# A change to a kernel

A Trainium2 kernel in Tile for eight cores. Each change is traced through the code before it is run; then its result is given, and at the end why.

## The inputs

From the reference program:

~~~python
kernel_name = 'mk_decoder_preln_d1_seqx_r8_8033e1'
~~~

The reference program's inputs, by name, type and shape, before any split over the cores:

~~~text
x: bfloat16 [8, 256, 128]
ctx_1024: bfloat16 [8, 1601, 128]
fside_BxS2_0: bfloat16 [8, 1601]
L0_attn_WQ_w: bfloat16 [128, 128]
L0_attn_WQ_b: bfloat16 [128]
L0_attn_WK_w: bfloat16 [128, 128]
L0_attn_WK_b: bfloat16 [128]
L0_attn_WV_w: bfloat16 [128, 128]
L0_attn_WV_b: bfloat16 [128]
L0_attn_Wo_w: bfloat16 [128, 128]
L0_attn_Wo_b: bfloat16 [128]
L0_xattn_wq: bfloat16 [128, 128]
L0_xattn_bq: bfloat16 [128]
L0_xattn_wk: bfloat16 [128, 128]
L0_xattn_bk: bfloat16 [128]
L0_xattn_wv: bfloat16 [128, 128]
L0_xattn_bv: bfloat16 [128]
L0_xattn_wo: bfloat16 [128, 128]
L0_xattn_bo: bfloat16 [128]
L0_ffn_gate_w: bfloat16 [8, 128]
L0_ffn_w_gate: bfloat16 [8, 128, 256]
L0_ffn_w_up: bfloat16 [8, 128, 256]
L0_ffn_w_down: bfloat16 [8, 256, 128]
~~~

## The kernel

This version passes the check below.

~~~python
import numpy as np
import ml_dtypes
from concourse import mybir, bass
BF = mybir.dt.bfloat16
F16 = mybir.dt.float16
F32 = mybir.dt.float32
ENG = mybir.EngineType
ALU = mybir.AluOpType
ACT = mybir.ActivationFunctionType
SCALE = float(1.0 / np.sqrt(8.0))
SHIFT = 24.0
NEG = -60000.0
B8 = ("core_a", "core_b", "hbm")
def input_shard_spec():
    return {
        "x": (B8, None, None),
        "ctx_1024": (B8, None, None),
        "fside_BxS2_0": (B8, None),
    }
def _tables():
    d = np.arange(128)
    j = d % 8
    perm = np.zeros((128, 128), np.float32)
    for e in range(128):
        if e % 8 < 4:
            perm[e + 4, e] = -1.0
        else:
            perm[e - 4, e] = 1.0
    eye = np.eye(128, dtype=np.float32)
    freq = 1.0 / 10000.0 ** (2.0 * np.arange(4) / 8.0)
    ang = freq[j % 4][:, None] * np.arange(256)[None, :]
    rowm = (d // 32)[:, None] == np.arange(4)[None, :]
    f32 = np.concatenate([np.cos(ang), np.sin(ang), rowm], 1).astype(np.float32)
    mask = np.where(d[:, None] > d[None, :], NEG, 0.0)
    hm = ((d // 8) % 4)[:, None, None] == np.arange(4)[None, :, None]
    hm = np.broadcast_to(hm, (128, 4, 128)).reshape(128, 512)
    hind = (d // 8)[:, None] == np.arange(16)[None, :]
    bm = d[:, None] == np.arange(16)[None, :]
    f16 = np.concatenate([eye, perm, mask, hm, hind, bm], 1).astype(np.float16)
    return f32, f16, eye.astype(ml_dtypes.bfloat16)
def kernel(tc, ins, outs):
    nc = tc.nc
    out = outs[0]
    V, S, T, G = nc.vector, nc.scalar, nc.tensor, nc.gpsimd
    t32, t16, tbf = _tables()
    d32 = nc.inline_tensor(t32, name="kt32")
    d16 = nc.inline_tensor(t16, name="kt16")
    dbf = nc.inline_tensor(tbf, name="ktbf")
    with (
        tc.sbuf_pool(name="const", bufs=1) as cp,
        tc.sbuf_pool(name="work", bufs=2) as wp,
        tc.sbuf_pool(name="pp", bufs=6) as pp,
        tc.psum_pool(name="ps", bufs=1) as ps,
    ):
        def big():
            return ps.tile([128, 1024], F32, name="big", tag="big", bufs=3)
        def small():
            return ps.tile([128, 512], F32, name="misc", tag="misc", bufs=1)
        def new_acc():
            return ps.tile([128, 512], F32, name="acc", tag="acc", bufs=1)
        ctxm = tc.manual_schedule(engines={ENG.PE, ENG.Activation, ENG.DVE, ENG.Pool, ENG.SP})
        ctxm.__enter__()
        def load(name, src, shape, eng=None, dt=BF):
            t = cp.tile(shape, dt, name=name)
            (eng or nc.sync).dma_start(out=t[:], in_=src)
            return t
        def row(n):
            return ins[n][:].rearrange("(o p) -> o p", o=1)
        def tl(name, shape, dt=F32):
            return cp.tile(shape, dt, name=name)
        tiny = tl("tiny", [128, 2])
        V.memset(tiny[:], 0.0)
        zt = tl("zt", [128, 512], F16)
        G.memset(zt[:], 0.0)
        nhalf = tl("nhalf", [128, 1])
        G.memset(nhalf[:], -0.5)
        S.activation(tiny[:, 1:2], tiny[:, 0:1], ACT.Exp)
        x_sb = tl("x_sb", [128, 2, 128], BF)
        xin = ins["x"][0].rearrange("(c p) d -> p c d", p=128)
        nc.sync.dma_start(out=x_sb[:, 0, :], in_=xin[:, 0, :])
        tb = tl("tb", [128, t16.shape[1]], F16)
        nc.sync.dma_start(out=tb[:, 0:256], in_=d16[:, 0:256])
        WK = load("WK", ins["L0_attn_WK_w"][:, :], [128, 128])
        WQ = load("WQ", ins["L0_attn_WQ_w"][:, :], [128, 128])
        nc.sync.dma_start(out=x_sb[:, 1, :], in_=xin[:, 1, :])
        vecA = tl("vecA", [2, 128], BF)
        nc.sync.dma_start(out=vecA[0:1, :], in_=row("L0_attn_WQ_b"))
        nc.sync.dma_start(out=vecA[1:2, :], in_=row("L0_attn_WK_b"))
        cs = load("cs", d32[:, :], [128, 516], dt=F32)
        WV = load("WV", ins["L0_attn_WV_w"][:, :], [128, 128])
        nc.sync.dma_start(out=tb[:, 256:], in_=d16[:, 256:])
        ctx = ins["ctx_1024"][0]
        ctxn = tl("ctxn", [128, 13, 128], BF)
        nc.sync.dma_start(out=ctxn[:, 0:12, :], in_=ctx[0:1536, :].rearrange("(p t) d -> p t d", t=12))
        IB = load("IB", dbf[:, :], [128, 128])
        vecB = tl("vecB", [4, 128], BF)
        for i, n in enumerate(["L0_attn_WV_b", "L0_xattn_bk", "L0_xattn_bq", "L0_xattn_bv"]):
            nc.sync.dma_start(out=vecB[i : i + 1, :], in_=row(n))
        Wo = load("Wo", ins["L0_attn_Wo_w"][:, :], [128, 128])
        ro1 = load("ro1", row("L0_attn_Wo_b"), [1, 128])
        wk = load("wk", ins["L0_xattn_wk"][:, :], [128, 128])
        wv = load("wv", ins["L0_xattn_wv"][:, :], [128, 128])
        wq = load("wq", ins["L0_xattn_wq"][:, :], [128, 128])
        wo = load("wo", ins["L0_xattn_wo"][:, :], [128, 128])
        ro2 = load("ro2", row("L0_xattn_bo"), [1, 128])
        nc.sync.dma_start(out=ctxn[0:65, 12, :], in_=ctx[1536:1601, :])
        gw = load("gw", ins["L0_ffn_gate_w"][:, :], [8, 128])
        wg = load("wg", ins["L0_ffn_w_gate"].rearrange("e d f -> d e f"), [128, 8, 256])
        wu = load("wu", ins["L0_ffn_w_up"].rearrange("e d f -> d e f"), [128, 8, 256])
        wd = load("wd", ins["L0_ffn_w_down"].rearrange("e (p t) d -> p e t d", t=2), [128, 8, 2, 128])
        I16, PERM, MASK = tb[:, 0:128], tb[:, 128:256], tb[:, 256:384]
        HM3 = tb[:, 384:896].rearrange("p (i q) -> p i q", i=4)
        HIND, BM = tb[:, 896:912], tb[:, 912:928]
        COS, SIN, ROWM = cs[:, 0:256], cs[:, 256:512], cs[:, 512:516]
        def warm(n, cols=512):
            p = big()
            for _ in range(n):
                T.matmul(out=p[:, 0:cols], lhsT=zt[:, 0:128], rhs=zt[:, 0:cols], start=True, stop=True, skip_group_check=True)
        warm(9)
        wl = tl("wl", [128, 14], BF)
        fs = ins["fside_BxS2_0"]
        G.dma_start(out=wl[:, 0:12], in_=fs[0, 0:1536].rearrange("(p t) -> p t", t=12))
        G.dma_start(out=wl[0:64, 12:13], in_=fs[0, 1536:1600].rearrange("(p o) -> p o", o=1))
        etile = tl("etile", [128, 8])
        G.memset(etile[:], float(np.e))
        vself = tl("vself", [128, 2, 16, 10], F16)
        V.memset(vself[:, :, :, 8:10], 1.0)
        nshift = tl("nshift", [128, 1])
        V.memset(nshift[:], -SHIFT)
        ones = tl("ones", [128, 128], BF)
        V.memset(ones[:], 1.0)
        KP = tl("KP", [128, 2, 128], BF)
        K13 = tl("K13", [128, 128], BF)
        VP = tl("VP", [128, 8, 2, 9], BF)
        def ln_stats(src, tag):
            mv = wp.tile([128, 2], F32, name="mv" + tag, tag="mv", bufs=3)
            st = wp.tile([128, 6], F32, name="st" + tag, tag="st")
            V.bn_stats(out=st[:], in_=src)
            V.bn_aggr(out=mv[:], in_=st[:])
            r = wp.tile([128, 1], F32, name="r" + tag, tag="r", bufs=3)
            V.tensor_scalar(out=r[:], in0=mv[:, 1:2], scalar1=1e-5, scalar2=None, op0=ALU.add)
            r2 = wp.tile([128, 1], F32, name="r2" + tag, tag="r2", bufs=3)
            G.tensor_tensor(out=r2[:], in0=r[:], in1=nhalf[:], op=ALU.pow)
            return mv, r2
        def ln_apply(src, mv, r2, tag):
            xn = wp.tile([128, 128], F16, name="xn" + tag, tag="xn")
            V.tensor_scalar(out=xn[:], in0=src, scalar1=mv[:, 0:1], scalar2=r2[:], op0=ALU.subtract, op1=ALU.mult)
            return xn
        def transpose_to(dst, src, eng=None):
            p = ps.tile([128, 128], F16, name="tp", tag="misc", bufs=1)
            T.transpose(out=p[:], in_=src, identity=I16)
            if eng is S:
                S.copy(out=dst, in_=p[:])
            else:
                V.tensor_copy(out=dst, in_=p[:])
        WT = tl("WT", [128, 640], BF)
        xnT = tl("xnT", [128, 256], F16)
        bqk = tl("bqk", [128, 2], BF)
        colB = tl("colB", [128, 4])
        ln = [None, None]
        ln[0] = ln_stats(x_sb[:, 0, :], "a0")
        wt = big()
        T.matmul(out=wt[:, 0:256], lhsT=WK[:], rhs=tb[:, 0:256], start=True, stop=True)
        T.matmul(out=wt[:, 256:512], lhsT=WQ[:], rhs=tb[:, 0:256], start=True, stop=True)
        S.copy(out=WT[:, 0:512], in_=wt[:, 0:512])
        ln[1] = ln_stats(x_sb[:, 1, :], "a1")
        m = small()
        T.matmul(out=m[:, 0:2], lhsT=vecA[0:2, :], rhs=I16[0:2, 0:2], start=True, stop=True)
        xn = [None, None]
        xn[0] = ln_apply(x_sb[:, 0, :], *ln[0], "a0")
        V.tensor_copy(out=bqk[:], in_=m[:, 0:2])
        prs = [None, None]
        def qkv_T(c):
            transpose_to(xnT[:, c * 128 : (c + 1) * 128], xn[c][:])
        def qkv_bias(c):
            pr = prs[c] = big()
            for i, (mat, b) in enumerate([(I16, 1), (I16, 0), (PERM, 1), (PERM, 0)]):
                o = (i // 2) * 512 + (i % 2) * 128
                T.matmul(out=pr[:, o : o + 128], lhsT=mat, rhs=bqk[:, b : b + 1].to_broadcast([128, 128]), start=i % 2 == 0, stop=False, skip_group_check=True)
        def qkv_proj(c):
            pr = prs[c]
            cc = slice(c * 128, (c + 1) * 128)
            for i, w in enumerate([0, 2, 1, 3]):
                o = (i // 2) * 512 + (i % 2) * 128
                T.matmul(out=pr[:, o : o + 128], lhsT=WT[:, w * 128 : (w + 1) * 128], rhs=xnT[:, cc], start=False, stop=True, skip_group_check=True)
        rope = tl("rope", [128, 2, 2, 128], F16)
        Qc = [tl(f"qc{c}", [128, 4, 128], F16) for c in range(2)]
        def qkv_rope(c):
            cc = slice(c * 128, (c + 1) * 128)
            pr = prs[c]
            ta = wp.tile([128, 2, 128], F32, name="ta")
            tb2 = wp.tile([128, 2, 128], F32, name="tb2")
            cb = COS[:, cc].unsqueeze(1).to_broadcast([128, 2, 128])
            sb = SIN[:, cc].unsqueeze(1).to_broadcast([128, 2, 128])
            V.tensor_tensor(out=ta[:], in0=pr[:, 0:256].rearrange("p (i q) -> p i q", i=2), in1=cb, op=ALU.mult)
            V.tensor_tensor(out=tb2[:], in0=pr[:, 512:768].rearrange("p (i q) -> p i q", i=2), in1=sb, op=ALU.mult)
            V.tensor_tensor(out=rope[:, c], in0=ta[:], in1=tb2[:], op=ALU.add)
            V.tensor_tensor(out=Qc[c][:], in0=rope[:, c, 1, :].unsqueeze(1).to_broadcast([128, 4, 128]), in1=HM3, op=ALU.mult)
        def qkv_v(c):
            vp = small()
            T.matmul(out=vp[:, 0:128], lhsT=xnT[:, c * 128 : (c + 1) * 128], rhs=WT[:, 512:640], start=True, stop=True)
            S.copy(out=vself[:, c, :, 0:8], in_=vp[:, 0:128].rearrange("p (h j) -> p h j", h=16))
        def s_mask(sc):
            for u in range(2):
                T.matmul(out=sc[:, u * 512 : (u + 1) * 512], lhsT=I16, rhs=MASK.unsqueeze(1).to_broadcast([128, 4, 128]), start=True, stop=False)
        def s_scores(sc, c, kt, half):
            for u in range(2):
                r = slice(64 * half + 32 * u, 64 * half + 32 * u + 32)
                T.matmul(out=sc[:, u * 512 : (u + 1) * 512], lhsT=rope[r, kt, 0, :], rhs=Qc[c][r].rearrange("p i q -> p (i q)"), start=kt != c, stop=True)
        def s_exp(sc):
            P = pp.tile([128, 1024], BF, name="P", tag="P")
            S.activation(P[:], sc[:], ACT.Exp, scale=SCALE, bias=nshift[:])
            return P
        def s_av(acc, P, kt, half, first):
            for hh in range(8):
                h = half * 8 + hh
                T.matmul(out=acc[:, h * 10 : h * 10 + 10], lhsT=P[:, hh * 128 : (hh + 1) * 128], rhs=vself[:, kt, h, :], start=first and hh == 0, stop=True, skip_group_check=True)
        xb = tl("xb", [128, 2, 128])
        bo2 = tl("bo2", [128, 128])
        WoT = tl("WoT", [128, 128], BF)
        x1 = tl("x1", [128, 2, 128])
        x2 = tl("x2", [128, 2, 128])
        xb2 = tl("xb2", [128, 2, 128])
        y = tl("y", [128, 2, 128], BF)
        QX = [tl(f"qx{c}", [128, 4, 128], F16) for c in range(2)]
        QU = [tl(f"qu{c}", [128, 128], F16) for c in range(2)]
        okt = tl("okt", [128, 4, 2, 16])
        def fin(acc, w, base, wT, dst, tag, k):
            st = {}
            def f1():
                r = wp.tile([128, 16], F32, name="rc" + tag, tag="rc")
                a3 = acc[:, 0 : 16 * w].rearrange("p (h j) -> p h j", h=16)
                V.reciprocal(out=r[:], in_=a3[:, :, 8])
                at = st["at"] = wp.tile([128, 16, 8], F16, name="at" + tag, tag="at")
                V.tensor_tensor(out=at[:], in0=a3[:, :, 0:8], in1=r[:].unsqueeze(2).to_broadcast([128, 16, 8]), op=ALU.mult)
                st["r"] = r
            def f2():
                st["aT"] = wp.tile([128, 128], F16, name="aT" + tag, tag="aT")
                transpose_to(st["aT"][:], st["at"][:].rearrange("p h j -> p (h j)"))
            def f3():
                o = small()
                T.matmul(out=o[:, 0:128], lhsT=st["aT"][:], rhs=wT, start=True, stop=True)
                V.tensor_tensor(out=dst, in0=base, in1=o[:, 0:128], op=ALU.add)
            return [f1, f2, f3]
        def to_q(c):
            st = {}
            def q1():
                st["ln"] = ln_stats(x1[:, c, :], f"b{c}")
            def q2():
                st["xn"] = ln_apply(x1[:, c, :], *st["ln"], f"b{c}")
            def xb_():
                G.tensor_tensor(out=xb2[:, c, :], in0=x1[:, c, :], in1=bo2[:], op=ALU.add)
            def q3():
                st["xT"] = wp.tile([128, 128], F16, name="x1T", tag="x1T")
                transpose_to(st["xT"][:], st["xn"][:])
            def q4():
                q = small()
                T.matmul(out=q[:, 0:128], lhsT=wq[:], rhs=st["xT"][:], start=True, stop=True)
                V.tensor_scalar(out=QU[c][:], in0=q[:, 0:128], scalar1=colB[:, 2:3], scalar2=None, op0=ALU.add)
                V.tensor_tensor(out=QX[c][:], in0=QU[c][:].unsqueeze(1).to_broadcast([128, 4, 128]), in1=HM3, op=ALU.mult)
            return [q1, q2, q3, q4, xb_]
        ctxT = tl("ctxT", [128, 14, 128], BF)
        KTr = tl("KTr", [128, 14, 128], BF)
        KTM = tl("KTM", [128, 4, 1536], BF)
        VX = tl("VX", [128, 12, 16, 9], BF)
        V13 = tl("V13", [128, 16, 9], BF)
        wf = tl("wf", [128, 14])
        gwT = tl("gwT", [128, 8], BF)
        def kv(b, ev=None):
            cT = ctxT[:, b * 4 : b * 4 + 4, :].rearrange("p t k -> p (t k)")
            kr = KTr[:, b * 4 : b * 4 + 4, :].rearrange("p t k -> p (t k)")
            def k1():
                p = ps.tile([128, 4, 128], BF, name="ctp", tag="misc", bufs=1)
                for t in range(4):
                    T.transpose(out=p[:, t, :], in_=ctxn[:, b * 4 + t, :], identity=IB[:])
                (S.copy if ev is S else V.tensor_copy)(out=ctxT[:, b * 4 : b * 4 + 4, :], in_=p[:])
            def k2():
                p = small()
                T.matmul(out=p[:], lhsT=wk[:], rhs=cT, start=True, stop=True)
                if ev is S:
                    S.activation(kr, p[:], ACT.Identity, bias=colB[:, 1:2])
                else:
                    V.tensor_scalar(out=kr, in0=p[:], scalar1=colB[:, 1:2], scalar2=None, op0=ALU.add)
            def km(g, eng):
                def f():
                    o = KTM[:, g, b * 512 : (b + 1) * 512]
                    if eng is V:
                        V.tensor_scalar(out=o, in0=kr, scalar1=ROWM[:, g : g + 1], scalar2=None, op0=ALU.mult)
                    else:
                        G.tensor_scalar(out=o, in0=kr, scalar1=ROWM[:, g : g + 1], scalar2=1.0, op0=ALU.mult, op1=ALU.mult)
                return f
            def k3():
                p = small()
                for t in range(4):
                    T.matmul(out=p[:, t * 128 : (t + 1) * 128], lhsT=ctxT[:, b * 4 + t, :], rhs=wv[:], start=True, stop=True, skip_group_check=True)
                V.tensor_tensor(
                    out=VX[:, b * 4 : b * 4 + 4, :, 0:8], in0=p[:].rearrange("p (t h j) -> p t h j", t=4, h=16),
                    in1=wf[:, b * 4 : b * 4 + 4].unsqueeze(2).unsqueeze(3).to_broadcast([128, 4, 16, 8]), op=ALU.mult,
                )
            return k1, k2, km, k3
        def kv_tail():
            st = {}
            def t1():
                p = ps.tile([128, 128], BF, name="ctp2", tag="misc", bufs=1)
                T.transpose(out=p[:, 0:65], in_=ctxn[0:65, 12, :], identity=IB[0:65, 0:65])
                V.tensor_copy(out=ctxT[:, 12, :].rearrange("p (s k) -> p s k", s=2), in_=p[:, 0:64].unsqueeze(1).to_broadcast([128, 2, 64]))
                V.tensor_copy(out=ctxT[:, 13, :], in_=p[:, 64:65].to_broadcast([128, 128]))
            def t2():
                p = small()
                T.matmul(out=p[:, 0:65], lhsT=wk[:], rhs=ctxT[:, 12:14, :].rearrange("p t k -> p (t k)")[:, 64:129], start=True, stop=True)
                V.tensor_scalar(out=KTr[:, 12, 0:65], in0=p[:, 0:65], scalar1=colB[:, 1:2], scalar2=None, op0=ALU.add)
                for pr_ in range(2):
                    for s_ in range(2):
                        g = pr_ + 2 * s_
                        G.tensor_copy(out=KP[32 * g : 32 * g + 32, pr_, 64 * s_ : 64 * s_ + 64], in_=KTr[32 * g : 32 * g + 32, 12, 0:64])
                V.tensor_scalar(out=K13[:, 0:16], in0=HIND, scalar1=KTr[:, 12, 64:65], scalar2=None, op0=ALU.mult)
            def t3():
                p = small()
                for t in (12, 13):
                    T.matmul(out=p[:, (t - 12) * 128 : (t - 11) * 128], lhsT=ctxT[:, t, :], rhs=wv[:], start=True, stop=True, skip_group_check=True)
                T.matmul(out=p[:, 256:264], lhsT=gw[:], rhs=I16[0:8, 0:8], start=True, stop=True, skip_group_check=True)
                p3 = p[:, 0:256].rearrange("p (t h j) -> p t h j", t=2, h=16)
                V.tensor_scalar(out=VP[0:64, :, 0, 0:8], in0=p3[0:64, 0, 0:8, :], scalar1=wf[0:64, 12:13], scalar2=None, op0=ALU.mult)
                V.tensor_scalar(out=VP[64:128, :, 1, 0:8], in0=p3[64:128, 0, 8:16, :], scalar1=wf[64:128, 12:13], scalar2=None, op0=ALU.mult)
                V.scalar_tensor_tensor(out=V13[:, :, 0:8], in0=p3[:, 1, :, :], scalar=wf[:, 13:14], in1=BM.unsqueeze(2).to_broadcast([128, 16, 8]), op0=ALU.mult, op1=ALU.mult)
                V.tensor_copy(out=gwT[:], in_=p[:, 256:264])
            return [t1, t2, t3]
        G.dma_start(out=wl[64:128, 12:13], in_=fs[0, 1536:1600].rearrange("(p o) -> p o", o=1))
        G.dma_start(out=wl[:, 13:14], in_=fs[0:1, 1600:1601].to_broadcast([128, 1]))
        G.memset(KP[:], 0.0)
        G.memset(K13[:], 0.0)
        G.memset(VP[:], 0.0)
        qkv_bias(0)
        qkv_T(0)
        T.matmul(out=wt[:, 512:640], lhsT=WV[:], rhs=I16, start=True, stop=True, skip_group_check=True)
        S.copy(out=WT[:, 512:640], in_=wt[:, 512:640])
        qkv_proj(0)
        xn[1] = ln_apply(x_sb[:, 1, :], *ln[1], "a1")
        qkv_rope(0)
        sc0 = [big(), big()]
        s_mask(sc0[0])
        s_mask(sc0[1])
        qkv_T(1)
        for h in range(2):
            s_scores(sc0[h], 0, 0, h)
        qkv_v(0)
        P0 = [s_exp(sc0[h]) for h in range(2)]
        qkv_bias(1)
        qkv_proj(1)
        qkv_rope(1)
        m = small()
        T.matmul(out=m[:, 0:128], lhsT=Wo[:], rhs=I16, start=True, stop=True)
        V.tensor_copy(out=WoT[:], in_=m[:, 0:128])
        m = small()
        T.matmul(out=m[:, 0:4], lhsT=vecB[0:4, :], rhs=I16[0:4, 0:4], start=True, stop=True)
        V.tensor_copy(out=colB[:], in_=m[:, 0:4])
        V.tensor_scalar(out=wf[:], in0=wl[:], scalar1=1e-20, scalar2=None, op0=ALU.add)
        bvr = tl("bvr", [128, 2, 128], BF)
        G.tensor_tensor(out=bvr[:, 0, :], in0=ones[:], in1=colB[:, 0:1].to_broadcast([128, 128]), op=ALU.mult)
        acc = new_acc()
        s1 = [(0, 0), (0, 1), (1, 0), (1, 1)]
        sc1 = [None] * 4
        P1 = [None] * 4
        def sc_emit(i):
            kt, h = s1[i]
            sc1[i] = big()
            if kt == 1:
                s_mask(sc1[i])
            s_scores(sc1[i], 1, kt, h)
        sc_emit(0)
        s_av(acc, P0[0], 0, 0, True)
        m = small()
        T.matmul(out=m[:, 0:128], lhsT=ones[0:1, :], rhs=ro1[:], start=True, stop=False)
        T.matmul(out=m[:, 0:128], lhsT=bvr[:, 0, :], rhs=WoT[:], start=False, stop=True)
        V.tensor_tensor(out=xb[:], in0=x_sb[:], in1=m[:, 0:128].unsqueeze(1).to_broadcast([128, 2, 128]), op=ALU.add)
        sc_emit(1)
        s_av(acc, P0[1], 0, 1, False)
        P1[0] = s_exp(sc1[0])
        f0 = fin(acc, 10, xb[:, 0, :], WoT[:], x1[:, 0, :], "s0", 0)
        f0[0]()
        sc_emit(2)
        f0[1]()
        P1[1] = s_exp(sc1[1])
        f0[2]()
        qkv_v(1)
        kb0 = kv(0, S)
        G.tensor_tensor(out=bvr[:, 1, :], in0=ones[:], in1=colB[:, 3:4].to_broadcast([128, 128]), op=ALU.mult)
        q0 = to_q(0)
        q0[0]()
        m = small()
        T.matmul(out=m[:, 0:128], lhsT=ones[0:1, :], rhs=ro2[:], start=True, stop=False)
        T.matmul(out=m[:, 0:128], lhsT=bvr[:, 1, :], rhs=wo[:], start=False, stop=True)
        S.copy(out=bo2[:], in_=m[:, 0:128])
        kb0[0]()
        P1[2] = s_exp(sc1[2])
        sc_emit(3)
        q0[1]()
        q0[2]()
        kb0[1]()
        P1[3] = s_exp(sc1[3])
        q0[3]()
        kb0[2](0, V)()
        kb0[2](1, V)()
        kb0[2](2, G)()
        kb0[2](3, G)()
        kb0[3]()
        G.tensor_copy(out=VX[:, :, :, 8], in_=wf[:, 0:12].unsqueeze(2).to_broadcast([128, 12, 16]))
        G.tensor_copy(out=VP[0:64, :, 0, 8], in_=wf[0:64, 12:13].to_broadcast([64, 8]))
        G.tensor_copy(out=VP[64:128, :, 1, 8], in_=wf[64:128, 12:13].to_broadcast([64, 8]))
        q0[4]()
        V.tensor_scalar(out=V13[:, :, 8], in0=BM, scalar1=wf[:, 13:14], scalar2=None, op0=ALU.mult)
        acc = new_acc()
        for i, (kt, h) in enumerate(s1):
            s_av(acc, P1[i], kt, h, i == 0)
        f1 = fin(acc, 10, xb[:, 1, :], WoT[:], x1[:, 1, :], "s1", 1)
        f1[0]()
        accs = [None, None]
        a_first = [True, True]
        def grp_scores(c, lhs):
            q = QX[c][:].rearrange("p i q -> p (i q)")
            sc = big()
            for u in range(2):
                T.matmul(out=sc[:, u * 512 : (u + 1) * 512], lhsT=lhs[u], rhs=q, start=True, stop=True)
            return sc
        def item(c, kind, t=0, half=0):
            if kind == "g":
                lhs = [KTM[:, 2 * half + u, t * 128 : (t + 1) * 128] for u in range(2)]
            else:
                lhs = [KP[:, 0, :], KP[:, 1, :]]
            return (c, kind, t, half, lhs)
        def av(it, P):
            c, kind, t, half, _ = it
            if accs[c] is None:
                accs[c] = new_acc()
            acc = accs[c]
            if kind == "g":
                for hh in range(8):
                    h = half * 8 + hh
                    T.matmul(out=acc[:, h * 9 : h * 9 + 9], lhsT=P[:, hh * 128 : (hh + 1) * 128], rhs=VX[:, t, h, :], start=a_first[c], stop=True, skip_group_check=True)
                    a_first[c] = False
            else:
                a4 = acc[:, 0:144].rearrange("p (s h j) -> p h s j", s=2, h=8)
                for h in range(8):
                    T.matmul(out=a4[:, h, :, :], lhsT=P[:, h * 128 : (h + 1) * 128], rhs=VP[:, h, :, :], start=False, stop=True, skip_group_check=True)
        def odd(c):
            def f():
                sc = small()
                T.matmul(out=sc[:, 0:128], lhsT=K13[:], rhs=QU[c][:], start=True, stop=True)
                P = wp.tile([128, 128], BF, name="P13", tag="P13")
                S.activation(P[:], sc[:, 0:128], ACT.Exp, scale=SCALE)
                odd.P = P
            def g():
                T.matmul(out=accs[c][:, 0:144], lhsT=odd.P[:], rhs=V13[:].rearrange("p h j -> p (h j)"), start=False, stop=True, skip_group_check=True)
            return [f, g]
        def ffn_pieces(c, last):
            st = {}
            def prep1():
                st["ln"] = ln_stats(x2[:, c, :], f"c{c}")
            def prep2():
                st["xn"] = ln_apply(x2[:, c, :], *st["ln"], f"c{c}")
            def prep3():
                xT = st["xT"] = wp.tile([128, 128], F16, name="x3T", tag="x3T")
                transpose_to(xT[:], st["xn"][:])
                st["hT"] = wp.tile([128, 16, 128], BF, name="hT", tag="hT")
                st["th"] = {}
                st["gu"] = {}
            def route1():
                p = small()
                T.matmul(out=p[:, 0:8], lhsT=st["xT"][:], rhs=gwT[:], start=True, stop=True)
                lg = st["lg"] = wp.tile([128, 8], F32, name="lg", tag="lg")
                V.tensor_copy(out=lg[:], in_=p[:, 0:8])
                m8 = st["m8"] = wp.tile([128, 8], F32, name="m8", tag="m8")
                V.max(out=m8[:], in_=lg[:])
                z = wp.tile([128, 8], F32, name="z", tag="z")
                V.tensor_scalar(out=z[:], in0=lg[:], scalar1=m8[:, 0:1], scalar2=None, op0=ALU.subtract)
                ex = st["ex"] = wp.tile([128, 8], F32, name="ex", tag="ex")
                G.tensor_tensor(out=ex[:], in0=etile[:], in1=z[:], op=ALU.pow)
            def route2():
                Z = wp.tile([128, 1], F32, name="Z", tag="Z")
                V.reduce_sum(out=Z[:], in_=st["ex"][:], axis=mybir.AxisListType.X)
                cw = st["cw"] = wp.tile([128, 8], F32, name="cw", tag="cw")
                sm = wp.tile([128, 1], F32, name="sm", tag="sm")
                V.scalar_tensor_tensor(out=cw[:], in0=st["lg"][:], scalar=st["m8"][:, 1:2], in1=st["ex"][:], op0=ALU.is_ge, op1=ALU.mult, accum_out=sm[:])
                V.scalar_tensor_tensor(out=sm[:], in0=Z[:], scalar=1e-20, in1=sm[:], op0=ALU.mult, op1=ALU.add)
                rs = wp.tile([128, 1], F32, name="rs", tag="rs")
                V.reciprocal(out=rs[:], in_=sm[:])
                V.tensor_scalar(out=cw[:], in0=cw[:], scalar1=rs[:], scalar2=1.0 if last else 0.5, op0=ALU.mult, op1=ALU.mult)
            def mm(qd):
                def f():
                    gu = st["gu"][qd] = big()
                    for k in range(4):
                        e, fh = (qd * 4 + k) // 2, k % 2
                        T.matmul(out=gu[:, k * 128 : (k + 1) * 128], lhsT=wg[:, e, fh::2], rhs=st["xT"][:], start=True, stop=True, skip_group_check=True)
                    for k in range(4):
                        e, fh = (qd * 4 + k) // 2, k % 2
                        T.matmul(out=gu[:, 512 + k * 128 : 512 + (k + 1) * 128], lhsT=wu[:, e, fh::2], rhs=st["xT"][:], start=True, stop=True, skip_group_check=True)
                return f
            def act(qd):
                def f():
                    th = st["th"][qd] = wp.tile([128, 512], F32, name="th", tag="th", bufs=4)
                    if last:
                        S.activation(th[:], st["gu"][qd][:, 0:512], ACT.Silu)
                    else:
                        S.activation(th[:], st["gu"][qd][:, 0:512], ACT.Tanh, scale=0.5)
                return f
            def mul(qd):
                def f():
                    th, gu = st["th"][qd], st["gu"][qd]
                    if not last:
                        V.scalar_tensor_tensor(out=th[:], in0=th[:], scalar=1.0, in1=gu[:, 0:512], op0=ALU.add, op1=ALU.mult)
                    V.tensor_tensor(out=st["hT"][:, qd * 4 : qd * 4 + 4, :].rearrange("p k q -> p (k q)"), in0=th[:], in1=gu[:, 512:1024], op=ALU.mult)
                return f
            def down(qd):
                def f():
                    yo = ps.tile([128, 512], F32, name="yo", tag=("misc", "acc")[qd % 2 if last else 0], bufs=1)
                    for e2 in range(2):
                        e = qd * 2 + e2
                        for fh in range(2):
                            T.matmul(out=yo[:, e2 * 128 : (e2 + 1) * 128], lhsT=st["hT"][:, e * 2 + fh, :], rhs=wd[:, e, fh, :], start=fh == 0, stop=fh == 1, skip_group_check=True)
                    st["yo", qd] = yo
                return f
            def comb(qd):
                def f():
                    yo = st["yo", qd]
                    for e2 in range(2):
                        e = qd * 2 + e2
                        cur = st.get(("c", e2), x2[:, c, :] if e2 == 0 else None)
                        dst = wp.tile([128, 128], F32, name="ya", tag=f"ya{e2}")[:]
                        if cur is None:
                            V.tensor_scalar(out=dst, in0=yo[:, e2 * 128 : (e2 + 1) * 128], scalar1=st["cw"][:, e : e + 1], scalar2=None, op0=ALU.mult)
                        else:
                            V.scalar_tensor_tensor(out=dst, in0=yo[:, e2 * 128 : (e2 + 1) * 128], scalar=st["cw"][:, e : e + 1], in1=cur, op0=ALU.mult, op1=ALU.add)
                        st["c", e2] = dst
                    if qd == 3:
                        V.tensor_tensor(out=y[:, c, :], in0=st["c", 0], in1=st["c", 1], op=ALU.add)
                return f
            return prep1, prep2, prep3, route1, route2, mm, act, mul, down, comb
        def seq(*fs_):
            def f():
                for g in fs_:
                    g()
            return f
        items = []
        hooks = {}
        for c in range(2):
            base = len(items)
            its = [item(c, "g", t, h) for t in range(12) for h in range(2)]
            its.insert(20, item(c, "p"))
            items += its
            o = odd(c)
            hooks.setdefault(base + 21, []).append(o[0])
            hooks.setdefault(base + 22, []).append(o[1])
        def hook(i, *f):
            hooks.setdefault(i, []).extend(f)
        q1 = to_q(1)
        kb1, kb2 = kv(1), kv(2)
        hook(0, f1[1])
        hook(1, f1[2], q1[0])
        hook(2, kb1[0], q1[1])
        hook(3, kb1[1])
        hook(4, kb1[2](0, V), kb1[2](1, V), kb1[2](2, G), kb1[2](3, G), kb1[3])
        hook(6, q1[2])
        hook(7, q1[3], q1[4])
        hook(9, kb2[0])
        hook(10, kb2[1])
        hook(11, kb2[2](0, V), kb2[2](1, V), kb2[2](2, G), kb2[2](3, G), kb2[3])
        for i, f in enumerate(kv_tail()):
            hook(13 + i, f)
        n = len(items)
        B = n // 2
        prep1, prep2, prep3, route1, route2, mm, act, mul, down, comb = ffn_pieces(0, False)
        def x0fin():
            x0 = fin(accs[0], 9, xb2[:, 0, :], wo[:], x2[:, 0, :], "x0", 2)
            hook(B, x0[1])
            hook(B + 1, x0[2], prep1)
            hook(B + 2, prep2)
            x0[0]()
        hook(B - 1, x0fin)
        hook(B + 3, prep3)
        hook(B + 4, route1)
        hook(B + 5, route2)
        for qd in range(4):
            b = B + 6 + 4 * qd
            hook(b, mm(qd), act(qd))
            hook(b + 1, mul(qd))
            hook(b + 2, down(qd), comb(qd))
        scs = {}
        scs[0] = grp_scores(0, items[0][4])
        scs[1] = grp_scores(0, items[1][4])
        for i in range(n):
            it = items[i]
            P = pp.tile([128, 1024], BF, name="P", tag="P")
            S.activation(P[:], scs.pop(i)[:], ACT.Exp, scale=SCALE)
            if i + 2 < n:
                scs[i + 2] = grp_scores(items[i + 2][0], items[i + 2][4])
            av(it, P)
            for f in hooks.get(i, []):
                f()
        xf = fin(accs[1], 9, xb2[:, 1, :], wo[:], x2[:, 1, :], "x1", 3)
        S.activation(tiny[:, 1:2], tiny[:, 0:1], ACT.Silu)
        for f in xf:
            f()
        prep1, prep2, prep3, route1, route2, mm, act, mul, down, comb = ffn_pieces(1, True)
        prep1()
        prep2()
        prep3()
        mm(0)()
        act(0)()
        route1()
        mm(1)()
        act(1)()
        mul(0)()
        mm(2)()
        act(2)()
        mul(1)()
        down(0)()
        mm(3)()
        act(3)()
        down(1)()
        mul(2)()
        route2()
        comb(0)()
        down(2)()
        mul(3)()
        comb(1)()
        down(3)()
        comb(2)()
        comb(3)()
        ctxm.__exit__(None, None, None)
        every = tl("every", [128, 8, 2, 128], BF)
        with tc.collective(replica_groups=[list(range(8))], shared_outs=[every[:]], sems=1) as cc:
            (recv,) = cc.sems
            cc.remote_dma_broadcast_einops(every[:], y[:], remote_sem=recv, repeat="R p c f -> S p R c f")
            cc.wait_inc(recv, 16, acquire=[every[:]])
        nc.sync.dma_start(out=out[:, :, :].rearrange("r (c p) f -> p r c f", p=128), in_=every[:])
~~~

## The check

Each version is built for the chip and then run in the instruction-level simulator with its race detector on. The run must end, and the outputs must be finite and agree with the reference within bounds. A version can fail by a data race, a semaphore race, a deadlock, NaN or inf, wrong values, a read of memory that it has not written, or a refusal by the build. The simulator fills memory that was never written with NaN and refuses most reads of bytes that still belong to an earlier tile. Tile gives a tile its slot at its first write; tiles of one tag take their slots in the order in which the code first writes them, while other ready work may be reordered; a deadlock over slots is found when the kernel is built.

## Change 1, to the kernel above

~~~diff
--- before.py
+++ after.py
@@ -80,27 +80,27 @@
         nc.sync.dma_start(out=x_sb[:, 0, :], in_=xin[:, 0, :])
         tb = tl("tb", [128, t16.shape[1]], F16)
         nc.sync.dma_start(out=tb[:, 0:256], in_=d16[:, 0:256])
+        vecA = tl("vecA", [2, 128], BF)
+        G.dma_start(out=vecA[0:1, :], in_=row("L0_attn_WQ_b"))
+        G.dma_start(out=vecA[1:2, :], in_=row("L0_attn_WK_b"))
         WK = load("WK", ins["L0_attn_WK_w"][:, :], [128, 128])
         WQ = load("WQ", ins["L0_attn_WQ_w"][:, :], [128, 128])
+        cs = load("cs", d32[:, :], [128, 516], dt=F32)
         nc.sync.dma_start(out=x_sb[:, 1, :], in_=xin[:, 1, :])
-        vecA = tl("vecA", [2, 128], BF)
-        nc.sync.dma_start(out=vecA[0:1, :], in_=row("L0_attn_WQ_b"))
-        nc.sync.dma_start(out=vecA[1:2, :], in_=row("L0_attn_WK_b"))
-        cs = load("cs", d32[:, :], [128, 516], dt=F32)
+        nc.sync.dma_start(out=tb[:, 256:], in_=d16[:, 256:])
         WV = load("WV", ins["L0_attn_WV_w"][:, :], [128, 128])
-        nc.sync.dma_start(out=tb[:, 256:], in_=d16[:, 256:])
         ctx = ins["ctx_1024"][0]
         ctxn = tl("ctxn", [128, 13, 128], BF)
         nc.sync.dma_start(out=ctxn[:, 0:12, :], in_=ctx[0:1536, :].rearrange("(p t) d -> p t d", t=12))
         IB = load("IB", dbf[:, :], [128, 128])
+        wk = load("wk", ins["L0_xattn_wk"][:, :], [128, 128])
         vecB = tl("vecB", [4, 128], BF)
         for i, n in enumerate(["L0_attn_WV_b", "L0_xattn_bk", "L0_xattn_bq", "L0_xattn_bv"]):
             nc.sync.dma_start(out=vecB[i : i + 1, :], in_=row(n))
         Wo = load("Wo", ins["L0_attn_Wo_w"][:, :], [128, 128])
         ro1 = load("ro1", row("L0_attn_Wo_b"), [1, 128])
-        wk = load("wk", ins["L0_xattn_wk"][:, :], [128, 128])
+        wq = load("wq", ins["L0_xattn_wq"][:, :], [128, 128])
         wv = load("wv", ins["L0_xattn_wv"][:, :], [128, 128])
-        wq = load("wq", ins["L0_xattn_wq"][:, :], [128, 128])
         wo = load("wo", ins["L0_xattn_wo"][:, :], [128, 128])
         ro2 = load("ro2", row("L0_xattn_bo"), [1, 128])
         nc.sync.dma_start(out=ctxn[0:65, 12, :], in_=ctx[1536:1601, :])
@@ -116,7 +116,7 @@
             p = big()
             for _ in range(n):
                 T.matmul(out=p[:, 0:cols], lhsT=zt[:, 0:128], rhs=zt[:, 0:cols], start=True, stop=True, skip_group_check=True)
-        warm(9)
+        warm(5)
         wl = tl("wl", [128, 14], BF)
         fs = ins["fside_BxS2_0"]
         G.dma_start(out=wl[:, 0:12], in_=fs[0, 0:1536].rearrange("(p t) -> p t", t=12))
@@ -137,10 +137,9 @@
             st = wp.tile([128, 6], F32, name="st" + tag, tag="st")
             V.bn_stats(out=st[:], in_=src)
             V.bn_aggr(out=mv[:], in_=st[:])
-            r = wp.tile([128, 1], F32, name="r" + tag, tag="r", bufs=3)
-            V.tensor_scalar(out=r[:], in0=mv[:, 1:2], scalar1=1e-5, scalar2=None, op0=ALU.add)
             r2 = wp.tile([128, 1], F32, name="r2" + tag, tag="r2", bufs=3)
-            G.tensor_tensor(out=r2[:], in0=r[:], in1=nhalf[:], op=ALU.pow)
+            V.tensor_scalar(out=mv[:, 1:2], in0=mv[:, 1:2], scalar1=1e-5, scalar2=None, op0=ALU.add)
+            G.tensor_tensor(out=r2[:], in0=mv[:, 1:2], in1=nhalf[:], op=ALU.pow)
             return mv, r2
         def ln_apply(src, mv, r2, tag):
             xn = wp.tile([128, 128], F16, name="xn" + tag, tag="xn")
@@ -163,7 +162,6 @@
         T.matmul(out=wt[:, 0:256], lhsT=WK[:], rhs=tb[:, 0:256], start=True, stop=True)
         T.matmul(out=wt[:, 256:512], lhsT=WQ[:], rhs=tb[:, 0:256], start=True, stop=True)
         S.copy(out=WT[:, 0:512], in_=wt[:, 0:512])
-        ln[1] = ln_stats(x_sb[:, 1, :], "a1")
         m = small()
         T.matmul(out=m[:, 0:2], lhsT=vecA[0:2, :], rhs=I16[0:2, 0:2], start=True, stop=True)
         xn = [None, None]
@@ -330,31 +328,30 @@
         G.memset(KP[:], 0.0)
         G.memset(K13[:], 0.0)
         G.memset(VP[:], 0.0)
+        qkv_T(0)
         qkv_bias(0)
-        qkv_T(0)
-        T.matmul(out=wt[:, 512:640], lhsT=WV[:], rhs=I16, start=True, stop=True, skip_group_check=True)
-        S.copy(out=WT[:, 512:640], in_=wt[:, 512:640])
         qkv_proj(0)
-        xn[1] = ln_apply(x_sb[:, 1, :], *ln[1], "a1")
+        ln[1] = ln_stats(x_sb[:, 1, :], "a1")
         qkv_rope(0)
         sc0 = [big(), big()]
         s_mask(sc0[0])
         s_mask(sc0[1])
-        qkv_T(1)
+        T.matmul(out=wt[:, 512:640], lhsT=WV[:], rhs=I16, start=True, stop=True, skip_group_check=True)
+        S.copy(out=WT[:, 512:640], in_=wt[:, 512:640])
         for h in range(2):
             s_scores(sc0[h], 0, 0, h)
-        qkv_v(0)
         P0 = [s_exp(sc0[h]) for h in range(2)]
+        xn[1] = ln_apply(x_sb[:, 1, :], *ln[1], "a1")
+        qkv_T(1)
+        vp = small()
+        T.matmul(out=vp[:, 0:128], lhsT=xnT[:, 0:128], rhs=WT[:, 512:640], start=True, stop=True)
+        V.tensor_copy(out=vself[:, 0, :, 0:8], in_=vp[:, 0:128].rearrange("p (h j) -> p h j", h=16))
         qkv_bias(1)
         qkv_proj(1)
         qkv_rope(1)
         m = small()
-        T.matmul(out=m[:, 0:128], lhsT=Wo[:], rhs=I16, start=True, stop=True)
-        V.tensor_copy(out=WoT[:], in_=m[:, 0:128])
-        m = small()
         T.matmul(out=m[:, 0:4], lhsT=vecB[0:4, :], rhs=I16[0:4, 0:4], start=True, stop=True)
         V.tensor_copy(out=colB[:], in_=m[:, 0:4])
-        V.tensor_scalar(out=wf[:], in0=wl[:], scalar1=1e-20, scalar2=None, op0=ALU.add)
         bvr = tl("bvr", [128, 2, 128], BF)
         G.tensor_tensor(out=bvr[:, 0, :], in0=ones[:], in1=colB[:, 0:1].to_broadcast([128, 128]), op=ALU.mult)
         acc = new_acc()
@@ -367,52 +364,60 @@
             if kt == 1:
                 s_mask(sc1[i])
             s_scores(sc1[i], 1, kt, h)
+        kb0 = kv(0)
+        m = small()
+        T.matmul(out=m[:, 0:128], lhsT=Wo[:], rhs=I16, start=True, stop=True)
+        V.tensor_copy(out=WoT[:], in_=m[:, 0:128])
         sc_emit(0)
         s_av(acc, P0[0], 0, 0, True)
+        kb0[0]()
+        sc_emit(1)
+        s_av(acc, P0[1], 0, 1, False)
+        f0 = fin(acc, 10, xb[:, 0, :], WoT[:], x1[:, 0, :], "s0", 0)
+        f0[0]()
+        P1[0] = s_exp(sc1[0])
+        P1[1] = s_exp(sc1[1])
         m = small()
         T.matmul(out=m[:, 0:128], lhsT=ones[0:1, :], rhs=ro1[:], start=True, stop=False)
         T.matmul(out=m[:, 0:128], lhsT=bvr[:, 0, :], rhs=WoT[:], start=False, stop=True)
         V.tensor_tensor(out=xb[:], in0=x_sb[:], in1=m[:, 0:128].unsqueeze(1).to_broadcast([128, 2, 128]), op=ALU.add)
-        sc_emit(1)
-        s_av(acc, P0[1], 0, 1, False)
-        P1[0] = s_exp(sc1[0])
-        f0 = fin(acc, 10, xb[:, 0, :], WoT[:], x1[:, 0, :], "s0", 0)
-        f0[0]()
+        f0[1]()
         sc_emit(2)
-        f0[1]()
-        P1[1] = s_exp(sc1[1])
         f0[2]()
-        qkv_v(1)
-        kb0 = kv(0, S)
-        G.tensor_tensor(out=bvr[:, 1, :], in0=ones[:], in1=colB[:, 3:4].to_broadcast([128, 128]), op=ALU.mult)
         q0 = to_q(0)
         q0[0]()
-        m = small()
-        T.matmul(out=m[:, 0:128], lhsT=ones[0:1, :], rhs=ro2[:], start=True, stop=False)
-        T.matmul(out=m[:, 0:128], lhsT=bvr[:, 1, :], rhs=wo[:], start=False, stop=True)
-        S.copy(out=bo2[:], in_=m[:, 0:128])
-        kb0[0]()
         P1[2] = s_exp(sc1[2])
         sc_emit(3)
+        kb0[1]()
         q0[1]()
+        P1[3] = s_exp(sc1[3])
         q0[2]()
-        kb0[1]()
-        P1[3] = s_exp(sc1[3])
-        q0[3]()
         kb0[2](0, V)()
-        kb0[2](1, V)()
         kb0[2](2, G)()
         kb0[2](3, G)()
+        kb0[2](1, V)()
+        q0[3]()
+        V.tensor_scalar(out=wf[:], in0=wl[:], scalar1=1e-20, scalar2=None, op0=ALU.add)
         kb0[3]()
-        G.tensor_copy(out=VX[:, :, :, 8], in_=wf[:, 0:12].unsqueeze(2).to_broadcast([128, 12, 16]))
-        G.tensor_copy(out=VP[0:64, :, 0, 8], in_=wf[0:64, 12:13].to_broadcast([64, 8]))
-        G.tensor_copy(out=VP[64:128, :, 1, 8], in_=wf[64:128, 12:13].to_broadcast([64, 8]))
-        q0[4]()
-        V.tensor_scalar(out=V13[:, :, 8], in0=BM, scalar1=wf[:, 13:14], scalar2=None, op0=ALU.mult)
         acc = new_acc()
         for i, (kt, h) in enumerate(s1):
+            if i == 2:
+                qkv_v(1)
             s_av(acc, P1[i], kt, h, i == 0)
         f1 = fin(acc, 10, xb[:, 1, :], WoT[:], x1[:, 1, :], "s1", 1)
+        def prep_late():
+            G.tensor_copy(out=VX[:, :, :, 8], in_=wf[:, 0:12].unsqueeze(2).to_broadcast([128, 12, 16]))
+            G.tensor_tensor(out=bvr[:, 1, :], in0=ones[:], in1=colB[:, 3:4].to_broadcast([128, 128]), op=ALU.mult)
+        def bo2_():
+            m = small()
+            T.matmul(out=m[:, 0:128], lhsT=ones[0:1, :], rhs=ro2[:], start=True, stop=False)
+            T.matmul(out=m[:, 0:128], lhsT=bvr[:, 1, :], rhs=wo[:], start=False, stop=True)
+            V.tensor_copy(out=bo2[:], in_=m[:, 0:128])
+            q0[4]()
+            G.tensor_copy(out=VP[0:64, :, 0, 8], in_=wf[0:64, 12:13].to_broadcast([64, 8]))
+            G.tensor_copy(out=VP[64:128, :, 1, 8], in_=wf[64:128, 12:13].to_broadcast([64, 8]))
+            V.tensor_scalar(out=V13[:, :, 8], in0=BM, scalar1=wf[:, 13:14], scalar2=None, op0=ALU.mult)
+        prep_late()
         f1[0]()
         accs = [None, None]
         a_first = [True, True]
@@ -474,7 +479,10 @@
                 z = wp.tile([128, 8], F32, name="z", tag="z")
                 V.tensor_scalar(out=z[:], in0=lg[:], scalar1=m8[:, 0:1], scalar2=None, op0=ALU.subtract)
                 ex = st["ex"] = wp.tile([128, 8], F32, name="ex", tag="ex")
-                G.tensor_tensor(out=ex[:], in0=etile[:], in1=z[:], op=ALU.pow)
+                if last:
+                    G.tensor_tensor(out=ex[:], in0=etile[:], in1=z[:], op=ALU.pow)
+                else:
+                    S.activation(ex[:], z[:], ACT.Exp)
             def route2():
                 Z = wp.tile([128, 1], F32, name="Z", tag="Z")
                 V.reduce_sum(out=Z[:], in_=st["ex"][:], axis=mybir.AxisListType.X)
@@ -485,34 +493,54 @@
                 rs = wp.tile([128, 1], F32, name="rs", tag="rs")
                 V.reciprocal(out=rs[:], in_=sm[:])
                 V.tensor_scalar(out=cw[:], in0=cw[:], scalar1=rs[:], scalar2=1.0 if last else 0.5, op0=ALU.mult, op1=ALU.mult)
-            def mm(qd):
-                def f():
-                    gu = st["gu"][qd] = big()
+            def mm2(p):
+                def f():
+                    gu = st["gu"][p] = small()
+                    for part, w in enumerate((wg, wu)):
+                        for fh in range(2):
+                            o = part * 256 + fh * 128
+                            T.matmul(out=gu[:, o : o + 128], lhsT=w[:, p, fh::2], rhs=st["xT"][:], start=True, stop=True, skip_group_check=True)
+                return f
+            def act2(p):
+                def f():
+                    th = st["th"][p] = wp.tile([128, 256], F32, name="th2", tag="th2", bufs=2)
+                    S.activation(th[:], st["gu"][p][:, 0:256], ACT.Tanh, scale=0.5)
+                return f
+            def mul2(p):
+                def f():
+                    th, gu = st["th"][p], st["gu"][p]
+                    V.scalar_tensor_tensor(out=th[:], in0=th[:], scalar=1.0, in1=gu[:, 0:256], op0=ALU.add, op1=ALU.mult)
+                    V.tensor_tensor(out=st["hT"][:, p * 2 : p * 2 + 2, :].rearrange("p k q -> p (k q)"), in0=th[:], in1=gu[:, 256:512], op=ALU.mult)
+                return f
+            def gmm(qd, part):
+                def f():
+                    t_ = st.get(("b", qd // 2, part))
+                    if t_ is None:
+                        t_ = st["b", qd // 2, part] = big()
+                    w = (wg, wu)[part]
                     for k in range(4):
                         e, fh = (qd * 4 + k) // 2, k % 2
-                        T.matmul(out=gu[:, k * 128 : (k + 1) * 128], lhsT=wg[:, e, fh::2], rhs=st["xT"][:], start=True, stop=True, skip_group_check=True)
-                    for k in range(4):
-                        e, fh = (qd * 4 + k) // 2, k % 2
-                        T.matmul(out=gu[:, 512 + k * 128 : 512 + (k + 1) * 128], lhsT=wu[:, e, fh::2], rhs=st["xT"][:], start=True, stop=True, skip_group_check=True)
+                        o = (qd % 2) * 512 + k * 128
+                        T.matmul(out=t_[:, o : o + 128], lhsT=w[:, e, fh::2], rhs=st["xT"][:], start=True, stop=True, skip_group_check=True)
                 return f
             def act(qd):
                 def f():
                     th = st["th"][qd] = wp.tile([128, 512], F32, name="th", tag="th", bufs=4)
-                    if last:
-                        S.activation(th[:], st["gu"][qd][:, 0:512], ACT.Silu)
+                    S.activation(th[:], st["b", qd // 2, 0][:, (qd % 2) * 512 : (qd % 2) * 512 + 512], ACT.Silu)
+                return f
+            def mul(qd):
+                def f():
+                    V.tensor_tensor(
+                        out=st["hT"][:, qd * 4 : qd * 4 + 4, :].rearrange("p k q -> p (k q)"), in0=st["th"][qd][:],
+                        in1=st["b", qd // 2, 1][:, (qd % 2) * 512 : (qd % 2) * 512 + 512], op=ALU.mult,
+                    )
+                return f
+            def down(qd, tailq=False):
+                def f():
+                    if tailq:
+                        yo = big()
                     else:
-                        S.activation(th[:], st["gu"][qd][:, 0:512], ACT.Tanh, scale=0.5)
-                return f
-            def mul(qd):
-                def f():
-                    th, gu = st["th"][qd], st["gu"][qd]
-                    if not last:
-                        V.scalar_tensor_tensor(out=th[:], in0=th[:], scalar=1.0, in1=gu[:, 0:512], op0=ALU.add, op1=ALU.mult)
-                    V.tensor_tensor(out=st["hT"][:, qd * 4 : qd * 4 + 4, :].rearrange("p k q -> p (k q)"), in0=th[:], in1=gu[:, 512:1024], op=ALU.mult)
-                return f
-            def down(qd):
-                def f():
-                    yo = ps.tile([128, 512], F32, name="yo", tag=("misc", "acc")[qd % 2 if last else 0], bufs=1)
+                        yo = ps.tile([128, 512], F32, name="yo", tag=("misc", "acc")[qd % 2 if last else 0], bufs=1)
                     for e2 in range(2):
                         e = qd * 2 + e2
                         for fh in range(2):
@@ -534,7 +562,7 @@
                     if qd == 3:
                         V.tensor_tensor(out=y[:, c, :], in0=st["c", 0], in1=st["c", 1], op=ALU.add)
                 return f
-            return prep1, prep2, prep3, route1, route2, mm, act, mul, down, comb
+            return dict(prep1=prep1, prep2=prep2, prep3=prep3, route1=route1, route2=route2, mm2=mm2, act2=act2, mul2=mul2, gmm=gmm, act=act, mul=mul, down=down, comb=comb)
         def seq(*fs_):
             def f():
                 for g in fs_:
@@ -548,8 +576,9 @@
             its.insert(20, item(c, "p"))
             items += its
             o = odd(c)
-            hooks.setdefault(base + 21, []).append(o[0])
-            hooks.setdefault(base + 22, []).append(o[1])
+            at_ = base + (21, 2)[c]
+            hooks.setdefault(at_, []).append(o[0])
+            hooks.setdefault(at_ + 1, []).append(o[1])
         def hook(i, *f):
             hooks.setdefault(i, []).extend(f)
         q1 = to_q(1)
@@ -557,33 +586,43 @@
         hook(0, f1[1])
         hook(1, f1[2], q1[0])
         hook(2, kb1[0], q1[1])
-        hook(3, kb1[1])
-        hook(4, kb1[2](0, V), kb1[2](1, V), kb1[2](2, G), kb1[2](3, G), kb1[3])
-        hook(6, q1[2])
-        hook(7, q1[3], q1[4])
+        hook(3, kb1[1], kb1[2](0, V), kb1[2](1, V), kb1[2](2, G), kb1[2](3, G))
+        hook(4, kb1[3])
+        hook(5, q1[2])
+        hook(6, q1[3])
+        hook(7, bo2_, q1[4])
         hook(9, kb2[0])
-        hook(10, kb2[1])
-        hook(11, kb2[2](0, V), kb2[2](1, V), kb2[2](2, G), kb2[2](3, G), kb2[3])
+        hook(10, kb2[1], kb2[2](0, V), kb2[2](1, V), kb2[2](2, G), kb2[2](3, G))
+        hook(11, kb2[3])
         for i, f in enumerate(kv_tail()):
             hook(13 + i, f)
         n = len(items)
         B = n // 2
-        prep1, prep2, prep3, route1, route2, mm, act, mul, down, comb = ffn_pieces(0, False)
+        F0 = ffn_pieces(0, False)
         def x0fin():
             x0 = fin(accs[0], 9, xb2[:, 0, :], wo[:], x2[:, 0, :], "x0", 2)
             hook(B, x0[1])
-            hook(B + 1, x0[2], prep1)
-            hook(B + 2, prep2)
+            hook(B + 1, x0[2], F0["prep1"])
+            hook(B + 2, F0["prep2"])
             x0[0]()
         hook(B - 1, x0fin)
-        hook(B + 3, prep3)
-        hook(B + 4, route1)
-        hook(B + 5, route2)
+        hook(B + 3, F0["prep3"])
+        hook(B + 4, F0["route1"])
+        late = []
+        b = B + 5
         for qd in range(4):
-            b = B + 6 + 4 * qd
-            hook(b, mm(qd), act(qd))
-            hook(b + 1, mul(qd))
-            hook(b + 2, down(qd), comb(qd))
+            for pp_ in range(2):
+                p = 2 * qd + pp_
+                hook(b, F0["mm2"](p))
+                hook(b + 1, F0["act2"](p), F0["mul2"](p))
+                b += 2
+            if qd == 0:
+                hook(b, F0["route2"])
+            if b < n - 1:
+                hook(b, F0["down"](qd), F0["comb"](qd))
+                b += 1
+            else:
+                late.append(qd)
         scs = {}
         scs[0] = grp_scores(0, items[0][4])
         scs[1] = grp_scores(0, items[1][4])
@@ -598,30 +637,43 @@
                 f()
         xf = fin(accs[1], 9, xb2[:, 1, :], wo[:], x2[:, 1, :], "x1", 3)
         S.activation(tiny[:, 1:2], tiny[:, 0:1], ACT.Silu)
-        for f in xf:
-            f()
-        prep1, prep2, prep3, route1, route2, mm, act, mul, down, comb = ffn_pieces(1, True)
-        prep1()
-        prep2()
-        prep3()
-        mm(0)()
+        F1 = ffn_pieces(1, True)
+        xf[0]()
+        for qd in late:
+            F0["down"](qd, True)()
+        xf[1]()
+        warm(6, 128)
+        xf[2]()
+        warm(24, 128)
+        F1["prep1"]()
+        for qd in late:
+            F0["comb"](qd)()
+        F1["prep2"]()
+        F1["prep3"]()
+        warm(6, 128)
+        gmm, act, mul, down, comb = (F1[k] for k in ("gmm", "act", "mul", "down", "comb"))
+        gmm(0, 0)()
+        F1["route1"]()
         act(0)()
-        route1()
-        mm(1)()
+        gmm(1, 0)()
         act(1)()
+        gmm(0, 1)()
         mul(0)()
-        mm(2)()
+        gmm(1, 1)()
+        mul(1)()
+        gmm(2, 0)()
         act(2)()
-        mul(1)()
+        gmm(3, 0)()
+        act(3)()
         down(0)()
-        mm(3)()
-        act(3)()
+        gmm(2, 1)()
+        mul(2)()
+        gmm(3, 1)()
         down(1)()
-        mul(2)()
-        route2()
+        F1["route2"]()
+        mul(3)()
         comb(0)()
         down(2)()
-        mul(3)()
         comb(1)()
         down(3)()
         comb(2)()
~~~

### Trace

1. Hunks in order.
 - Loads reordered; `vecA` moves to the Pool queue; `warm(9)` becomes `warm(5)`.
 - `ln_stats` drops tag `r` and adds epsilon in place in `mv[:, 1:2]`.
 - Prologue: `ln_stats` for chunk 1, `qkv_T(0)`, the `wt[:, 512:640]` matmul and its copy all move; `qkv_v(0)` is inlined with a Vector copy.
 - Middle: `kb0`, `WoT`, `xb`, `wf`, `bo2`, `q0[4]`, column 8 of `VX`, `VP` and `V13`, and `qkv_v(1)` move (several take tag `misc`).
 - `route1` uses `ACT.Exp` for chunk 0. The FFN is split into `mm2/act2/mul2` (misc, `th2`) for chunk 0 and `gmm/act/mul` (big) for chunk 1.
 - Hooks are renumbered; `odd(1)` goes to base+2; `late` and `warm` calls appear in the tail.

2. Loads. `vecA` is written by two plain `G.dma_start` calls with matching dtype, and first read by `T.matmul(out=m[:, 0:2], lhsT=vecA[0:2, :]...)` afterwards. `cs`, `wk` and `wq` are still loaded before their readers. Legal.

3. `ln_stats`. `bn_aggr` writes both columns, the add rewrites column 1, and Pool reads column 1. Does `ln_apply` need the raw variance? It takes `mv[:, 0:1]` and `r2[:]` only, so nobody does.

4. Tag `big`, three slots of two banks (6 banks; misc and acc make 8). First writes: warm takes A, `wt` B, `prs[0]` C, `sc0[0]` takes A. `sc0[1]` is written on PE before the late `wt[:, 512:640]` matmul, so B is still live. Does it wait for ever? C's last reader is `qkv_rope(0)`, whose Vector reads come earlier in the code and need `qkv_proj(0)`, `ln_stats` a1 and the `cs` load, which wait on DMA. Slots come from a free pool, so C serves. The late matmul targets the second bank of `wt`, and its start flag clears nothing in bank one. A strict rotation would have stuck here, but the pool is not one.

5. Next `big` tiles: `prs[1]` takes B after `S.copy(out=WT[:, 512:640]...)`; `sc1[0]` and `sc1[1]` take A and C after the two P0 exps; `sc1[2]` takes a slot freed by `qkv_rope(1)` or `P1[0]`; `sc_emit(3)` likewise has earlier exps to free one. Tag `P` has 6 buffers for 2+4 tiles. Every wait points backward in the code.

6. `vself[:, 0]` needs `xnT[:, 0:128]` and `WT[:, 512:640]`, both written above. `vself[:, 1]` is written by `qkv_v(1)` at i == 2, just before the first kt = 1 pass; passes i = 0, 1 use kt = 0 only. That misc matmul sits in another bank from `acc`, so it cannot clear acc's written bits.

7. Middle, tag `misc`, one slot: colB, WoT, ctp, xb's m, f0[1], f0[2], kb0[1], q0[2], q0[3], kb0[3], qkv_v(1). Each is read inside its own piece before the next first write. `f0[0]` now precedes the write of `xb`, but `base` is read only in `f3`, after `V.tensor_tensor(out=xb[:]...`. `wf` is written before `kb0[3]` and before `prep_late`.

8. Late initialisers. `VX[:, :, :, 8]` is filled in `prep_late`, before item 0. `bvr[:, 1]` is also there; `bo2_` at hook 7 reads it, then `q0[4]` and, in the same hook, `q1[4]` read `bo2`. VP and V13 column 8 come at hook 7; the pair item is index 20 and `odd(0)` runs at 21 and 22. `xb2[:, 0]` is needed at hook 26. All written in time.

9. Key blocks: block 1 is needed by item 8, whose scores are issued at i = 6, and KTM is made at hook 3, VX at hook 4. Block 2: item 16, scores at i = 14, hooks 10 and 11. QX[1] at hook 6; item 25's scores at i = 23.

10. `odd(1)`: base 25, so hooks 27 and 28. `accs[1]` is created by item 25; half 0 writes columns 0–71 with one start, half 1 at item 26 writes 72–143. The hook 28 matmul over 0:144 with start=False therefore adds. By the Trainium skill's PSUM page a write without `first_mm` accumulates where the bit is set, and all these are. K13, V13 and QU[1] are complete.

11. Chunk 0 FFN hooks. n = 50, B = 25: prep3 28, route1 29. qd 0: mm2(0) 30, act2/mul2 31, mm2(1) 32, 33, then route2, down(0), comb(0) at 34. qd 1: 35–38, down 39. qd 2: 40–43, down 44. qd 3: 45–48, then b = 49 is not < 49, so late = [3]. Each mm2 holds misc until the next index; does any other misc user fall between? `odd(1)`, formerly at 46–47, is now at 27–28, and nothing else remains past 29. No circular wait.

12. Indices: `mm2(p)` puts gate at 0:256 and up at 256:512 of one bank in finished column groups, `mul2` writes `hT[:, 2p:2p+2]`, and `down` reads `e * 2 + fh` with e = p. The 0.5 factor for Tanh stays in `cw`. `ACT.Exp` of `z` equals the former power of e. Values agree.

13. Tail. `down(3, True)` takes a big slot, released by the late `comb(3)`; `warm` tiles have no readers. F1: b(0,0), b(0,1), b(1,0) fill three slots; b(1,1) at `gmm(2, 1)` needs one, and `act(0)`, `act(1)` have already been issued for b(0,0). `gmm(1, 0)` writes columns 512–1023, which `act(1)` reads.

14. yo in F1: down(0) misc, down(1) acc (accs[1] last read by `xf[0]`), comb(0) before down(2), comb(1) before down(3). `route2` precedes comb(0). `hT` has two buffers for F0 and F1. F0's `comb(3)` writes `y[:, 0]` before the collective. Vector operands take one PSUM tensor each, as the skill's PSUM page requires.

15. Weighing: no fault found. The riskiest new access is the late `wt[:, 512:640]` matmul behind `s_mask(sc0[1])`; the earlier `qkv_rope(0)` frees `prs[0]`'s slot and closes it. The remaining doubt is slot allocation there. A pass is expected.

Verdict before the run: it passes the check (chance of passing: 85 in 100).

### Result

The version passed the check.

## Why change 1 passed

A near version deadlocked:

~~~text
concourse.bass_interp.DeadlockException: Deadlock detected!
Tile misc_1283 (needed by I-1284, InstMatmult from kernel.py::453) is waiting for a slot of tag 'misc' (without tag= or offset=, a tile's tag is its name) of pool 'ps' (bufs=1); all of that tag's slots are held by misc_1265.
If the tiles on a line above must be live at the same time, raise bufs= for their tag or give some of them another tag.
Core 0, ins I-1286, InstActivation from kernel.py::455 deadlocked waiting for instruction I-1284, InstMatmult from kernel.py::453 to complete in instruction I-1286
[cut]
~~~

From that version to this one:

~~~diff
--- before.py
+++ after.py
@@ -536,7 +536,10 @@
                     )
                 return f
-            def down(qd):
-                def f():
-                    yo = ps.tile([128, 512], F32, name="yo", tag=("misc", "acc")[qd % 2 if last else 0], bufs=1)
+            def down(qd, tailq=False):
+                def f():
+                    if tailq:
+                        yo = big()
+                    else:
+                        yo = ps.tile([128, 512], F32, name="yo", tag=("misc", "acc")[qd % 2 if last else 0], bufs=1)
                     for e2 in range(2):
                         e = qd * 2 + e2
@@ -574,6 +577,7 @@
             items += its
             o = odd(c)
-            hooks.setdefault(base + 21, []).append(o[0])
-            hooks.setdefault(base + 22, []).append(o[1])
+            at_ = base + (21, 2)[c]
+            hooks.setdefault(at_, []).append(o[0])
+            hooks.setdefault(at_ + 1, []).append(o[1])
         def hook(i, *f):
             hooks.setdefault(i, []).extend(f)
@@ -637,5 +641,5 @@
         xf[0]()
         for qd in late:
-            F0["down"](qd)()
+            F0["down"](qd, True)()
         xf[1]()
         warm(6, 128)
~~~

The place closest to breaking is tag `misc`, which has one slot. `mm2(6)` is hooked at item 45 and writes `gu = small()`; `act2(6)` and `mul2(6)`, its readers, run at item 46. `odd(1)`'s first half also takes `small()`. With `at_ = base + (21, 2)[c]`, chunk 1 runs it at 25 + 2 = 27, after `x0[2]` at 26 has read its `misc` tile and before `prep3` at 28. No `misc` tile is open there.

In the near version it ran at 46. Its hook was registered before the FFN's, so it came first in that item's list: its matmul needed `misc`, still held by `mm2(6)`. The kernel fixes engine order with `tc.manual_schedule`, so `odd(1)`'s activation stood before `act2(6)` on the Scalar queue. The message bears this out: I-1284, a matmul, wants a slot held by `misc_1265`, and I-1286, an activation, waits for it. Counted from the hunk headers, lines 453 and 455 are the matmul and the activation of `odd`. The 17 numbers between 1265 and 1283 are what the code issues from `mm2(6)`'s tile to that of `odd(1)`: four matmuls of `mm2(6)`, then item 46's `P` tile, its exp, one `big` tile, two score matmuls and eight matmuls of `av`.

The second edit closes a second cycle which that run never reached (not run): a `misc` tile `yo` from the late `down(3)` would stay open until `comb(3)`, while `xf[1]` needs `misc` in between. `yo = big()` avoids it.

The rule comes from the message: a new tile waits until its tag has a free slot.

On a chip. No chip run of this version is shown, and a pass in the simulator leaves that open.

The trace in hindsight. Step 11 decided it: it found the `misc` hold between `mm2` and `mul2`, and saw that `odd(1)` had left 46 and 47.

One step has false words. Step 11: "nothing else remains past 29". `down(qd)` of chunk 0 also takes `misc`, at 34, 39 and 44; each is read by `comb(qd)` in the same hook, so none falls between an `mm2` and its readers.

Step 13 noted the `big()` slot of the late `down`, without the `misc` clash with `xf[1]` that it avoids. The pass settles the doubt left in steps 4 and 15 about `sc0[1]` for this build.

To carry over. When work in a one-slot PSUM tag is split so that its tile stays open across hook indices, under a manual schedule, list every other user of that tag by index and by registration order within an index, and check that none is issued before the readers that free the slot.
